# A change to a kernel

A Trainium2 kernel in raw Bass. Each change is traced through the code before it is run; then its result is given, and at the end why.

## The inputs

The reference program's inputs, by name, type and shape:

~~~text
x: float32 [6250, 256]
src: int32 [206250]
dst: int32 [206250]
edge_weight: float32 [206250]
L0_gnn_epsilon: float32 [1, 1]
L0_gnn_w1: float32 [512, 256]
L0_gnn_b1: float32 [512]
L0_gnn_g1: float32 [512]
L0_gnn_beta1: float32 [512]
L0_gnn_w2: float32 [256, 512]
L0_gnn_b2: float32 [256]
L0_gnn_g2: float32 [256]
L0_gnn_beta2: float32 [256]
L0_ffn_Wr: float32 [256, 8]
L0_ffn_br: float32 [8]
L0_ffn_ln_g: float32 [8, 256]
L0_ffn_ln_b: float32 [8, 256]
L0_ffn_W1: float32 [8, 256, 1024]
L0_ffn_b1: float32 [8, 1024]
L0_ffn_W2: float32 [8, 1024, 256]
L0_ffn_b2: float32 [8, 256]
~~~

## The kernel

This version passes the check below. Parts that the changes do not touch are left out, as marked.

~~~python
from contextlib import ExitStack
import concourse.bass as bass
from concourse import mybir
P = 128
F32 = mybir.dt.float32
I32 = mybir.dt.int32
ALU = mybir.AluOpType
ACT = mybir.ActivationFunctionType
AX_X = mybir.AxisListType.X
DVE = mybir.EngineType.DVE
LN_EPS = 1e-5
RING = 16
HALF = RING // 2
SELS = 4
GROUP = 7
ROUTED = 2
class Chain:
    def __init__(self, eng, sem):
        self.eng, self.sem, self.n, self.loop = eng, sem, 0, None
    def value(self):
        if self.loop is None:
            return self.n
        i, start, per = self.loop
        return i * per + self.n
    def __call__(self, ins):
        self.n += 1
        ins.then_inc(self.sem, 1)
        self.eng.wait_ge(self.sem, self.value())
    def enter(self, i, per):
        self.loop = (i, self.n, per)
    def leave(self, passes):
        _, start, per = self.loop
        assert self.n - start == per, (self.n - start, per)
        self.n, self.loop = start + per * passes, None
def gnn_moe(nc, x, src_rows, dst_rows, weight_rows, src_cols, dst_cols, weight_cols, epsilon,
            w1t, w2t, gnn_rows, g1t, beta1t, wr, br, ln_gt, ln_bt, expert_w1, expert_w2,
            expert_bias, consts, out):
    NODES, D = x.shape
    NT = NODES // P
    NG = NT // GROUP
# ... lines 41 to 53 stand in the diff
    slot_out = nc.dram_tensor("slot_outputs", (SLOT_TILES * P, D), F32, kind="Internal").ap()
    with ExitStack() as ctx:
        def sb(name, shape, dt=F32):
            return ctx.enter_context(nc.sbuf_tensor(name, shape, dt))
        def sem(name):
            return ctx.enter_context(nc.semaphore(name))
        region_a = sb("region_a", [P, E * DC * FF])
        region_b = sb("region_b", [P, E * FC * D])
        agg = sb("agg", [P, NT * D])
        const = sb("const", [P, 4 * P + 1])
        ident, before, iota, ones = (const[:, n * P:(n + 1) * P] for n in range(4))
        bank = [ctx.enter_context(nc.psum_tensor(f"bank{n}", [P, BOUND], F32)) for n in range(8)]
        xn = region_a[:, 0:NT * D]
        used = [0]
        def carve(n, dt=F32):
            at = used[0]
            used[0] += n
            assert used[0] <= E * FC * D
            view = region_b[:, at:at + n]
            return view if dt is F32 else view.bitcast(dt)
        w1_sb = sb("w1_sb", [P, DC * HID])
        w2_sb = sb("w2_sb", [P, HC * D])
        rows_sb = sb("rows_sb", [P, HID + 3 * D])
        b1_row, b2_row, g2_row, beta2_row = (rows_sb[:, a:b] for a, b in (
            (0, HID), (HID, HID + D), (HID + D, HID + 2 * D), (HID + 2 * D, HID + 3 * D)))
        small = sb("small", [P, 2 * HC + DC * E + E + 2 * E * DC + 1])
        at = 0
        views = []
        for width in (HC, HC, DC * E, E, E * DC, E * DC, 1):
            views.append(small[:, at:at + width])
            at += width
        g1_col, beta1_col, wr_sb, br_row, ln_g_col, ln_b_col, eps_col = views
        logits = sb("logits", [P, NT * E])
        share = sb("share", [P, ROUTED * NT])
# ... lines 88 to 96 stand in the diff
        staged = carve(RING, I32)
        border = carve(5 * P)
        border_rows = carve(3 * P)
        border_at = carve(1, I32)
# ... lines 101 to 120 stand in the diff
            at = used_agg[0]
            used_agg[0] += n
            assert used_agg[0] <= NT * D
            view = agg[:, at:at + n]
            return view if dt is F32 else view.bitcast(dt)
        x_in = carve_agg(2 * D).rearrange("p (r d) -> p r d", r=2)
        xt = carve_agg(2 * D).rearrange("p (r d) -> p r d", r=2)
        bias = carve_agg(2 * (FF + D)).rearrange("p (r d) -> p r d", r=2)
# ... lines 129 to 144 left out
        s_dstf = sem("dst_float_ready")
# ... lines 146 to 151 left out
        s_staged = sem("indices_staged")
        s_gather = [sem(f"gathered{n}") for n in range(RING)]
        s_select = sem("selection_ready")
        s_partial = sem("partial_sum_ready")
        s_added = sem("partial_sum_added")
        s_claimed = sem("slots_claimed")
# ... lines 158 to 166 stand in the diff
        s_z1, s_z1t, s_a1, s_m2, s_h2 = (sem(n) for n in ("z1_ready", "z1_turned", "act1_ready", "product2_ready", "product2_taken"))
        s_y, s_yt, s_yc, s_lg, s_lt = (sem(n) for n in ("y_ready", "y_turned", "y_copied", "logits_ready", "logits_taken"))
        s_shift, s_exp, s_both, s_count, s_routed = (sem(n) for n in ("shifted_ready", "exponentials_ready", "choice_ready", "counts_ready", "routing_ready"))
        s_row = sem("row_tile_staged")
        s_sent = [sem(f"rows_sent{k}") for k in range(GROUP)]
        s_wait = sem("pool_waited")
        s_settle = sem("dve_settled")
# ... lines 174 to 176 left out
        s_xt, s_xs, s_f1, s_hb, s_ht, s_ge, s_f2, s_ys = (sem(n) for n in (
# ... lines 178 to 184 left out
        s_sum = sem("sum_ready")
        s_out = sem("out_stored")
        block = ctx.enter_context(nc.Block())
        def group_rows(dram, g):
# ... lines 189 to 200 stand in the diff
            for g in range(NG):
                sp.wait_ge(s_xn, g + 1)
                sp.dma_start(group_rows(x_scratch, g), tiled(xn[:, g * GROUP * D:(g + 1) * GROUP * D])).then_inc(s_xn_stored, 16)
            params = ((w1_sb[:, :].rearrange("p (c n) -> p c n", c=DC), w1t.rearrange("(c p) n -> p c n", p=P)),
                      (w2_sb[:, :].rearrange("p (c n) -> p c n", c=HC), w2t.rearrange("(c p) n -> p c n", p=P)),
                      (rows_sb[:, :], gnn_rows.to_broadcast([P, HID + 3 * D])), (g1_col, g1t), (beta1_col, beta1t),
                      (wr_sb.rearrange("p (c n) -> p c n", c=DC), wr.rearrange("(c p) n -> p c n", p=P)),
                      (br_row, br.to_broadcast([P, E])), (ln_g_col, ln_gt), (ln_b_col, ln_bt),
                      (eps_col, epsilon.to_broadcast([P, 1])))
            for dst, src in params:
                sp.dma_start(dst, src).then_inc(s_param, 16)
# ... lines 212 to 234 stand in the diff
            def load_rows(j, r):
                sp.dma_start(x_in[:, r, :], slot_in[bass.ds(j * P, P), :]).then_inc(s_xin[r], 16)
# ... lines 237 to 260 stand in the diff
            with sp.Fori(0, NG - 1) as g:
                sp.wait_ge(s_sum, (g + 1) * GROUP)
                sp.dma_start(group_rows(out, g), tiled(x1_group)).then_inc(s_out, 16)
                sp.wait_ge(s_out, (g + 1) * 16)
                load_x1(g + 1)
            sp.wait_ge(s_sum, NT)
            sp.dma_start(group_rows(out, NG - 1), tiled(x1_group)).then_inc(s_out, 16)
            sp.wait_ge(s_out, 16 * NG)
        @block.scalar
        def _(act):
            for g in range(NG):
# ... lines 272 to 309 stand in the diff
                for half in range(2):
                    act.wait_ge(s_ht, j * 2 + half + 1)
                    nc.scalar.activation(hid_t[:, half * BOUND:(half + 1) * BOUND], bank[half][:, :], ACT.Gelu).then_inc(s_ge, 1)
            with act.Fori(0, PAIRS) as i:
# ... lines 314 to 317 left out
            def stage(g, first):
                if not first:
                    act.wait_ge(s_sum, g * GROUP)
                nc.scalar.copy(slot_stage.rearrange("p (c k) -> p c k", c=ROUTED),
                               place[:, :].rearrange("p (c t) -> p c t", c=ROUTED)[:, :, bass.ds(g * GROUP, GROUP)]).then_inc(s_idx, 1)
# ... lines 323 to 326 left out
        def _(pool):
            nc.gpsimd.memset(zeros[:, :], 0.0).then_inc(s_zero, 1)
            pool.wait_ge(s_border_at, 1)
            for n, rows in enumerate((src_rows, dst_rows, weight_rows)):
                dst = border_rows[:, n * P:(n + 1) * P]
                pool.indirect_dma_start(dst[0:NT - 1, :] if n == 2 else dst[0:NT - 1, :].bitcast(I32), None, rows,
                                        bass.IndirectOffsetOnAxis(ap=border_at[0:NT - 1, :], axis=0)).then_inc(s_border_rows, 16)
            pool.wait_ge(s_xn_stored, 16 * NG)
# ... lines 335 to 344 left out
            with pool.Fori(0, NG) as g:
                for k in range(GROUP):
                    pool.wait_ge(s_row, g * GROUP + k + 1)
                    pool.sem_inc(s_wait, 1)
                    for c in range(ROUTED):
                        at = place_stage[:, c * GROUP + k:c * GROUP + k + 1]
                        pool.indirect_dma_start(slot_in, bass.IndirectOffsetOnAxis(ap=at, axis=0), row_stage[:, k, :], None).then_inc(s_sent[k], 16)
            for r in range(2):
                pool.wait_ge(s_y_stored[r], 16 * ((SLOT_TILES + 1 - r) // 2))
            def fetch(g, first):
                pool.wait_ge(s_idx, g + 1)
                for k in range(GROUP):
                    if not first:
                        pool.wait_ge(s_sum, g * GROUP + k + 1 - GROUP)
                    pool.sem_inc(s_wait, 1)
                    for c, dst in enumerate((first_y, second_y)):
                        at = slot_stage[:, c * GROUP + k:c * GROUP + k + 1]
                        pool.indirect_dma_start(dst[:, k, :], None, slot_out, bass.IndirectOffsetOnAxis(ap=at, axis=0)).then_inc(s_pair[k], 16)
# ... lines 363 to 366 left out
        def _(pe):
            pe.sem_inc(s_partial, RING)
            pe.wait_ge(s_const, 16)
            pe.wait_ge(s_dstf, 1)
            CH = ET // 4
            for n in range(4):
                nc.tensor.matmul(bank[n][:, 0:CH], ones[0:1, :], dstf[0:1, n * CH:(n + 1) * CH], start=True, stop=True).then_inc(s_bcast, 1)
# ... lines 374 to 431 stand in the diff
            pe.wait_ge(s_weights, 32 * E)
            def turn_rows(j, r, m):
                pe.wait_ge(s_xin[r], m * 16 + 16)
                for c in range(DC):
                    ins = nc.tensor.transpose(bank[4][:, c * P:(c + 1) * P], x_in[:, r, c * P:(c + 1) * P], ident)
                ins.then_inc(s_xt, 1)
            def up(j, r, e):
                pe.wait_ge(s_xs, j + 1)
                for half in range(2):
                    for c in range(DC):
                        w = w1_all[:, bass.ds(e * (DC * FF) + (c * FF + half * BOUND), BOUND)]
                        ins = nc.tensor.matmul(bank[2 + half][:, :], xt[:, r, c * P:(c + 1) * P], w, start=(c == 0), stop=(c == DC - 1))
                    ins.then_inc(s_f1, 1)
            def turn_hidden(j):
                for half in range(2):
                    pe.wait_ge(s_hb, j * 2 + half + 1)
                    for c in range(4):
                        at = half * BOUND + c * P
                        ins = nc.tensor.transpose(bank[half][:, c * P:(c + 1) * P], hid[:, at:at + P], ident)
                    ins.then_inc(s_ht, 1)
            def down(j, e):
                for c in range(FC):
# ... lines 454 to 456 left out
                    ins = nc.tensor.matmul(bank[5][:, 0:D], hid_t[:, c * P:(c + 1) * P], w, start=(c == 0), stop=(c == FC - 1))
                ins.then_inc(s_f2, 1)
# ... lines 459 to 461 left out
            turn_rows(1, 1, 0)
            def slot_tile(j, r, m, e, e_next):
                turn_hidden(j)
                if e_next is not None:
                    up(j + 1, 1 - r, e_next)
                if m is not None:
                    turn_rows(j + 2, r, m + 1)
                if m is None:
                    pe.wait_ge(s_ys, j)
                down(j, e)
            with pe.Fori(0, PAIRS) as i:
                _, e = nc.values_load_multi_w_load_instructions(tile_expert[0:1, bass.ds(i * 2, 4)], engines=[mybir.EngineType.PE], min_val=0, max_val=E - 1)
                for r in range(2):
                    slot_tile(i * 2 + r, r, i, e[r], e[r + 1])
            for j in range(2 * PAIRS, SLOT_TILES):
                e = [pe.value_load(tile_expert[0:1, n:n + 1], min_val=0, max_val=E - 1) for n in range(j, min(j + 2, SLOT_TILES))] + [None]
                slot_tile(j, j % 2, j // 2 if j + 2 < SLOT_TILES else None, e[0], e[1])
        @block.vector
        def _(dve):
# ... lines 481 to 497 stand in the diff
            border_of = const[0:NT - 1, 4 * P:4 * P + 1]
            chain(dve.tensor_scalar(junk, lo_f[0:NT - 1, :], border_of, None, ALU.is_lt))
            chain(dve.tensor_reduce(cnt, junk, AX_X, ALU.add))
            dve.tensor_scalar(dead, cnt, 0.5, 65536.0, ALU.is_lt, ALU.mult)
            dve.tensor_scalar(border_at[0:NT - 1, :], cnt, -1.0, 0.0, ALU.add, ALU.max).then_inc(s_border_at, 1)
            dve.wait_ge(s_border_rows, 48)
            chain(dve.tensor_scalar(base, border_of, -128.0, None, ALU.mult))
            dve.tensor_copy(border[0:NT - 1, 0:P], border_rows[0:NT - 1, 0:P].bitcast(I32))
            dve.tensor_copy(border[0:NT - 1, 2 * P:3 * P], border_rows[0:NT - 1, 2 * P:3 * P])
            chain(dve.tensor_scalar(base, base, dead, None, ALU.add))
            dve.tensor_scalar(border[0:NT - 1, P:2 * P], border_rows[0:NT - 1, P:2 * P].bitcast(I32), base, None, ALU.add).then_inc(s_border_in, 1)
# ... lines 509 to 518 stand in the diff
                for k in range(GROUP):
                    t = g * GROUP + k
                    ins = dve.bn_stats(stats[:, k * 6:k * 6 + 6], xn[:, t * D:(t + 1) * D])
                chain(ins)
                for k in range(GROUP):
                    ins = dve.bn_aggr(moments[:, 2 * k:2 * k + 2], stats[:, k * 6:k * 6 + 6])
                chain(ins)
                dve.tensor_scalar(moments[:, 1::2], moments[:, 1::2], LN_EPS, None, ALU.add).then_inc(s_sqrt_in, 1)
                dve.wait_ge(s_sqrt, g + 1)
                chain(dve.reciprocal(rstd[:, :], rstd[:, :]))
                for k in range(GROUP):
                    t = g * GROUP + k
                    ins = dve.tensor_scalar(xn[:, t * D:(t + 1) * D], xn[:, t * D:(t + 1) * D], moments[:, 2 * k:2 * k + 1],
                                            rstd[:, k:k + 1], ALU.subtract, ALU.mult)
                ins.then_inc(s_xn, 1)
            dve.sem_inc(s_plan, 1)
            def build_select(n, k):
                dve.tensor_scalar(select[:, k % SELS, :], iota, rel_sb[:, bass.ds(n, 1)], wgt_sb[:, bass.ds(n, 1)],
# ... lines 537 to 623 stand in the diff
            def over_experts(per_tok):
                return per_tok.rearrange("p (t e) -> p t e", e=1).to_broadcast([P, NT, E])
            def over_tokens(per_e):
                return per_e.rearrange("p (t e) -> p t e", t=1).to_broadcast([P, NT, E])
            top, total, key_top, denom = per_token
            chain(dve.tensor_reduce(top, te(logits[:, :]), AX_X, ALU.max))
            dve.tensor_tensor(te(work), te(logits[:, :]), over_experts(top), ALU.subtract).then_inc(s_shift, 1)
# ... lines 631 to 645 left out
            dve.tensor_tensor(both, onehot0, onehot1, ALU.add).then_inc(s_both, 1)
# ... lines 647 to 687 left out
            def stage_rows(g, first):
                for k in range(GROUP):
# ... lines 690 to 693 left out
                    dve.tensor_copy(row_stage[:, k, :], agg[:, bass.ds((g * GROUP + k) * D, D)]).then_inc(s_row, 1)
# ... lines 695 to 698 left out
            def scale_rows(j, r, e):
                dve.wait_ge(s_xt, j + 1)
                for c in range(DC):
                    at = bass.ds(e * DC + c, 1)
                    ins = dve.tensor_scalar(xt[:, r, c * P:(c + 1) * P], bank[4][:, c * P:(c + 1) * P], ln_g_col[:, at], ln_b_col[:, at], ALU.mult, ALU.add)
                ins.then_inc(s_xs, 1)
            def add_bias(j, r, m):
                dve.wait_ge(s_bias[r], m * 16 + 16)
                for half in range(2):
                    cols = slice(half * BOUND, (half + 1) * BOUND)
                    dve.wait_ge(s_f1, j * 2 + half + 1)
                    dve.tensor_tensor(hid[:, cols], bank[2 + half][:, :], bias[:, r, cols], ALU.add).then_inc(s_hb, 1)
            def take_output(j, r):
                dve.wait_ge(s_y_free, j + 1)
                dve.wait_ge(s_f2, j + 1)
                dve.tensor_tensor(y_sb[:, r, :], bank[5][:, 0:D], bias[:, r, FF:FF + D], ALU.add).then_inc(s_ys, 1)
            dve.sem_inc(s_y_free, 2)
            e0, e1 = (dve.value_load(tile_expert[0:1, n:n + 1], min_val=0, max_val=E - 1) for n in range(2))
            scale_rows(0, 0, e0)
            add_bias(0, 0, 0)
            scale_rows(1, 1, e1)
            def slot_tile(j, r, m, m_next, e_after):
                if m_next is not None:
                    add_bias(j + 1, 1 - r, m_next)
                if e_after is not None:
                    scale_rows(j + 2, r, e_after)
                take_output(j, r)
            with dve.Fori(0, PAIRS) as i:
                _, e = nc.values_load_multi_w_load_instructions(tile_expert[0:1, bass.ds(i * 2, 4)], engines=[DVE], min_val=0, max_val=E - 1)
# ... lines 728 to 732 left out
            with dve.Fori(0, NG) as g:
                dve.wait_ge(s_x1g, g * 16 + 16)
                for k in range(GROUP):
                    dve.wait_ge(s_pair[k], g * (16 * ROUTED) + 16 * ROUTED)
                    cols = slice(k * D, (k + 1) * D)
                    for c, y in enumerate((first_y, second_y)):
                        ins = dve.scalar_tensor_tensor(out=x1_group[:, cols], in0=y[:, k, :], scalar=share[:, bass.ds(g * GROUP + (c * NT + k), 1)],
                                                       in1=x1_group[:, cols], op0=ALU.mult, op1=ALU.add)
                        if c == 0:
                            ins.then_inc(s_half, 1)
                            dve.wait_ge(s_half, g * GROUP + k + 1)
                    ins.then_inc(s_sum, 1)
# ... lines 745 to 749 left out
    N, D = inp["x"].shape
# ... lines 751 to 754 left out
    tiles = -(-edges // (P * RING)) * RING
# ... lines 756 to 759 left out
    src, dst, wgt = rows(inp["src"], 0), rows(inp["dst"], nodes - 1), rows(inp["edge_weight"], 0)
# ... lines 761 to 784 left out
~~~

## The check

Each version is built for the chip and then run in the instruction-level simulator with its race detector on. The run must end, and the outputs must be finite and agree with the reference within bounds. A version can fail by a data race, a semaphore race, a deadlock, NaN or inf, wrong values, a read of memory that it has not written, or a refusal by the build. The simulator fills memory that was never written with NaN and refuses most reads of bytes that still belong to an earlier tile.

## Change 1, to the kernel above

~~~diff
--- before.py
+++ after.py
@@ -41,13 +41,14 @@
     ET = src_rows.shape[0]
     STEPS = ET + NT - 1
     PASSES = STEPS // RING
+    BORDER_PASSES = (NT - 1) // RING
     HID = w1t.shape[1]
     DC, HC = D // P, HID // P
     E, _, FF = expert_w1.shape
     FC = FF // P
     SLOT_TILES = (ROUTED * NODES + E * (P - 1)) // P
     BOUND = 512
-    assert ET % RING == 0 and STEPS % RING == 0 and NG * GROUP == NT and D == 256 and FF == 1024
+    assert ET % RING == 0 and (NT - 1) % RING == 0 and NG * GROUP == NT and D == 256 and FF == 1024
     x_scratch = nc.dram_tensor("normed_nodes", (NODES, D), F32, kind="Internal").ap()
     x1_scratch = nc.dram_tensor("after_gnn", (NODES, D), F32, kind="Internal").ap()
     slot_in = nc.dram_tensor("slot_inputs", (SLOT_TILES * P, D), F32, kind="Internal").ap()
@@ -88,9 +89,9 @@
         place = sb("place", [P, ROUTED * NT], I32)
         tile_expert = sb("tile_expert", [P, P], I32)
         zeros = sb("zeros", [P, D])
-        COLS = STEPS + 4
+        COLS = STEPS + RING
         src_sb, lo_sb = carve(COLS, I32), carve(COLS, I32)
-        rel_sb, wgt_sb, dstf = carve(COLS), carve(COLS), carve(COLS)
+        rel_sb, wgt_sb, dstf = carve(COLS), carve(COLS), carve(ET)
         dst_sb = carve(ET, I32)
         gathered = carve(RING * D).rearrange("p (r d) -> p r d", r=RING)
         select = carve(SELS * P).rearrange("p (r d) -> p r d", r=SELS)
@@ -101,20 +102,20 @@
         stats = carve(GROUP * 6)
         moments = carve(GROUP * 2)
         rstd = carve(GROUP)
+        at = NT * D
+        views = []
+        for width in (HID, HID, D, D, D, D, D, D, 6, 2, 1):
+            views.append(region_a[:, at:at + width])
+            at += width
+        hidden, act1t, h0, h0t, second, x_tile, normed, yt, n_stats, n_moments, n_rstd = views
+        assert at <= E * DC * FF
         used[0] = 0
-        x_group, hidden, second = carve(GROUP * D), carve(GROUP * HID), carve(GROUP * D)
-        normed = carve(GROUP * D)
-        h0 = carve(2 * D).rearrange("p (r d) -> p r d", r=2)
-        h0t = carve(2 * D).rearrange("p (r d) -> p r d", r=2)
-        act1t = carve(2 * HID).rearrange("p (r d) -> p r d", r=2)
-        yt = carve(2 * D).rearrange("p (r d) -> p r d", r=2)
-        g_stats, g_moments, g_rstd = carve(GROUP * 6), carve(GROUP * 2), carve(GROUP)
         scores, onehot0, onehot1, both, work, running, other = (carve(NT * E) for _ in range(7))
         per_token = [carve(NT) for _ in range(4)]
         ahead = [carve(E) for _ in range(5)]
         ends = carve(P * E)
         expert_f = carve(P)
-        row_stage = second.rearrange("p (k d) -> p k d", k=GROUP)
+        row_stage = carve(GROUP * D).rearrange("p (k d) -> p k d", k=GROUP)
         place_stage = carve(GROUP * ROUTED, I32)
         used_agg = [0]
         def carve_agg(n, dt=F32):
@@ -158,9 +159,9 @@
         s_param = sem("parameters_loaded")
         s_zero = sem("zero_tile_ready")
         s_cleared = sem("slots_cleared")
-        s_xg = sem("x_group_loaded")
-        s_xg_free = sem("x_group_used")
-        s_x1 = sem("x1_group_ready")
+        s_xg = sem("x_tile_loaded")
+        s_x1 = sem("x1_ready")
+        s_node = sem("node_layer_step")
         s_x1_stored = sem("x1_stored")
         s_h0, s_h0t, s_h0c, s_m1, s_h1 = (sem(n) for n in ("h0_ready", "h0_turned", "h0_copied", "product1_ready", "product1_taken"))
         s_var, s_dev = sem("group_variance_ready"), sem("group_deviation_ready")
@@ -189,12 +190,12 @@
             return dram[bass.ds(g * (GROUP * P), GROUP * P), :].rearrange("(t p) d -> p t d", p=P)
         def tiled(view):
             return view.rearrange("p (t d) -> p t d", d=D)
-        PER_GROUP = 15
+        PER_TILE = 17
         LOOKED = 2
         PAIRS = (SLOT_TILES - LOOKED) // 2
         @block.sync
         def _(sp):
-            for src, dst in ((dst_cols, dst_sb[:, 0:ET]), (src_cols, src_sb[:, 0:ET]), (weight_cols, wgt_sb[:, 0:ET])):
+            for src, dst in ((dst_cols, dst_sb), (src_cols, src_sb[:, NT - 1:STEPS]), (weight_cols, wgt_sb[:, NT - 1:STEPS])):
                 sp.dma_start(dst, src).then_inc(s_edges, 16)
             sp.dma_start(const[:, :], consts).then_inc(s_const, 16)
             sp.dma_start(tiled(xn), x.rearrange("(t p) d -> p t d", p=P)).then_inc(s_x, 16)
@@ -212,23 +213,24 @@
             sp.wait_ge(s_zero, 1)
             sp.dma_start(slot_in.rearrange("(t p) d -> p t d", p=P),
                          zeros[:, :].rearrange("p (t d) -> p t d", t=1).to_broadcast([P, SLOT_TILES, D])).then_inc(s_cleared, 16)
-            sp.wait_ge(s_added, SELS + STEPS)
-            sp.dma_start(tiled(x_group), group_rows(x, 0)).then_inc(s_xg, 16)
-            with sp.Fori(0, NG - 1) as g:
-                sp.wait_ge(s_x1, g + 1)
-                sp.dma_start(group_rows(x1_scratch, g), tiled(x_group)).then_inc(s_x1_stored, 16)
-                sp.wait_ge(s_x1_stored, (g + 1) * 16)
-                sp.wait_ge(s_xg_free, g + 1)
-                sp.dma_start(tiled(x_group), group_rows(x, g + 1)).then_inc(s_xg, 16)
-            sp.wait_ge(s_x1, NG)
-            sp.dma_start(group_rows(x1_scratch, NG - 1), tiled(x_group)).then_inc(s_x1_stored, 16)
+            def node_rows(dram, t):
+                return dram[bass.ds(t * P, P), :]
+            sp.dma_start(x_tile, node_rows(x, 0)).then_inc(s_xg, 16)
+            with sp.Fori(0, NT - 1) as t:
+                sp.wait_ge(s_x1, t + 1)
+                sp.dma_start(node_rows(x1_scratch, t), x_tile).then_inc(s_x1_stored, 16)
+                sp.wait_ge(s_x1_stored, t * 16 + 16)
+                sp.wait_ge(s_y, t + 1)
+                sp.dma_start(x_tile, node_rows(x, t + 1)).then_inc(s_xg, 16)
+            sp.wait_ge(s_x1, NT)
+            sp.dma_start(node_rows(x1_scratch, NT - 1), x_tile).then_inc(s_x1_stored, 16)
             sp.wait_ge(s_routed, 1)
             for e in range(E):
                 sp.dma_start(w1_all[:, e * DC * FF:(e + 1) * DC * FF].rearrange("p (c n) -> p c n", c=DC),
                              expert_w1[e].rearrange("(c p) n -> p c n", p=P)).then_inc(s_weights, 16)
             for k in range(GROUP):
                 sp.wait_ge(s_sent[k], 16 * ROUTED * NG)
-            sp.wait_ge(s_x1_stored, 16 * NG)
+            sp.wait_ge(s_x1_stored, 16 * NT)
             for e in range(E):
                 sp.dma_start(w2_all[:, e * FC * D:(e + 1) * FC * D].rearrange("p (c n) -> p c n", c=FC),
                              expert_w2[e].rearrange("(c p) n -> p c n", p=P)).then_inc(s_weights, 16)
@@ -237,24 +239,30 @@
             def load_bias(j, r):
                 e = sp.value_load(tile_expert[0:1, bass.ds(j, 1)], min_val=0, max_val=E - 1)
                 sp.dma_start(bias[:, r, :], expert_bias[bass.ds(e, 1), :].to_broadcast([P, FF + D])).then_inc(s_bias[r], 16)
-            def slot_tile(j, r, m, more):
-                if more:
-                    sp.wait_ge(s_xt, j + 1)
-                    load_rows(j + LOOKED, r)
+            AHEAD = 2 * LOOKED
+            def slot_tile(j, r, m):
+                load_more = not isinstance(j, int) or j + AHEAD < SLOT_TILES
+                if load_more:
+                    sp.wait_ge(s_xt, j + LOOKED + 1)
+                    load_rows(j + AHEAD, r)
                 sp.wait_ge(s_ys, j + 1)
                 sp.dma_start(slot_out[bass.ds(j * P, P), :], y_sb[:, r, :]).then_inc(s_y_stored[r], 16)
-                if more:
+                if load_more or j + LOOKED < SLOT_TILES:
                     load_bias(j + LOOKED, r)
                 sp.wait_ge(s_y_stored[r], m * 16 + 16)
                 sp.sem_inc(s_y_free, 1)
             for j in range(LOOKED):
                 load_rows(j, j)
                 load_bias(j, j)
-            with sp.Fori(0, PAIRS) as i:
+            for j in range(LOOKED):
+                sp.wait_ge(s_xt, j + 1)
+                load_rows(j + LOOKED, j)
+            SP_PAIRS = (SLOT_TILES - AHEAD) // 2
+            with sp.Fori(0, SP_PAIRS) as i:
                 for r in range(2):
-                    slot_tile(i * 2 + r, r, i, True)
-            for j in range(2 * PAIRS, SLOT_TILES):
-                slot_tile(j, j % 2, j // 2, j + LOOKED < SLOT_TILES)
+                    slot_tile(i * 2 + r, r, i)
+            for j in range(2 * SP_PAIRS, SLOT_TILES):
+                slot_tile(j, j % 2, j // 2)
             def load_x1(g):
                 sp.dma_start(tiled(x1_group), group_rows(x1_scratch, g)).then_inc(s_x1g, 16)
             load_x1(0)
@@ -272,38 +280,56 @@
                 act.wait_ge(s_sqrt_in, g + 1)
                 nc.scalar.activation(rstd[:, :], moments[:, 1::2], ACT.Sqrt).then_inc(s_sqrt, 1)
             act.wait_ge(s_plan, 1)
-            with act.Fori(0, PASSES) as i:
+            act.wait_ge(s_param, 160)
+            def stage_indices(i, h, first=False):
+                if not first:
+                    act.wait_ge(s_partial, i * RING + (h + 1) * HALF)
+                nc.scalar.copy(staged[:, h * HALF:(h + 1) * HALF],
+                               src_sb[:, bass.ds(i * RING + h * HALF, HALF)]).then_inc(s_staged, 1)
+            def deviation(t, n):
+                act.wait_ge(s_var, t * 4 + n + 1)
+                nc.scalar.activation(n_rstd, n_moments[:, 1:2], ACT.Sqrt).then_inc(s_dev, 1)
+            def node_tile(t):
+                act.wait_ge(s_h0t, t + 1)
+                nc.scalar.copy(h0t, bank[4][:, 0:D]).then_inc(s_h0c, 1)
+                deviation(t, 0)
+                yield
+                act.wait_ge(s_z1t, t + 1)
+                for c in range(HC):
+                    ins = nc.scalar.activation(act1t[:, c * P:(c + 1) * P], bank[6][:, c * P:(c + 1) * P], ACT.Relu,
+                                               bias=beta1_col[:, c:c + 1], scale=g1_col[:, c:c + 1])
+                ins.then_inc(s_a1, 1)
+                deviation(t, 1)
+                deviation(t, 2)
+                act.wait_ge(s_yt, t + 1)
+                nc.scalar.copy(yt, bank[4][:, 0:D]).then_inc(s_yc, 1)
+                deviation(t, 3)
+                yield
+            for h in range(2):
+                stage_indices(0, h, True)
+            with act.Fori(0, BORDER_PASSES) as i:
                 for h in range(2):
-                    act.wait_ge(s_partial, i * RING + (h + 1) * HALF)
-                    nc.scalar.copy(staged[:, h * HALF:(h + 1) * HALF],
-                                   src_sb[:, bass.ds(i * RING + h * HALF, HALF)]).then_inc(s_staged, 1)
-            act.wait_ge(s_param, 160)
-            with act.Fori(0, NG) as g:
-                def deviation(n):
-                    act.wait_ge(s_var, g * 4 + n + 1)
-                    nc.scalar.activation(g_rstd, g_moments[:, 1::2], ACT.Sqrt).then_inc(s_dev, 1)
-                for k in range(GROUP):
-                    act.wait_ge(s_h0t, g * GROUP + k + 1)
-                    if k >= 2:
-                        act.wait_ge(s_m1, g * GROUP + k - 1)
-                    nc.scalar.copy(h0t[:, k % 2, :], bank[k % 2][:, 0:D]).then_inc(s_h0c, 1)
-                deviation(0)
-                for k in range(GROUP):
-                    act.wait_ge(s_z1t, g * GROUP + k + 1)
-                    if k >= 2:
-                        act.wait_ge(s_m2, g * GROUP + k - 1)
-                    for c in range(HC):
-                        ins = nc.scalar.activation(act1t[:, k % 2, c * P:(c + 1) * P], bank[4 + k % 2][:, c * P:(c + 1) * P], ACT.Relu,
-                                                   bias=beta1_col[:, c:c + 1], scale=g1_col[:, c:c + 1])
-                    ins.then_inc(s_a1, 1)
-                deviation(1)
-                deviation(2)
-                for k in range(GROUP):
-                    act.wait_ge(s_yt, g * GROUP + k + 1)
-                    if k >= 2:
-                        act.wait_ge(s_lg, g * GROUP + k - 1)
-                    nc.scalar.copy(yt[:, k % 2, :], bank[k % 2][:, 0:D]).then_inc(s_yc, 1)
-                deviation(3)
+                    stage_indices(i + 1, h)
+            tiles_done = act.alloc_register("tiles_done_act")
+            act.reg_mov(tiles_done, 0)
+            with act.Fori(BORDER_PASSES, PASSES) as i:
+                complete = act.value_load(lo_sb[0:1, bass.ds(i * RING, 1)], min_val=0, max_val=NT)
+                with act.If_lt(tiles_done, complete):
+                    part = node_tile(act.snap(tiles_done, min_val=0, max_val=NT - 1))
+                    for h in range(2):
+                        next(part)
+                        stage_indices(i + 1, h)
+                    for _ in part:
+                        pass
+                    act.reg_add(tiles_done, tiles_done, 1)
+                with act.Else():
+                    for h in range(2):
+                        stage_indices(i + 1, h)
+            with act.Fori(0, NT):
+                with act.If_lt(tiles_done, NT):
+                    for _ in node_tile(act.snap(tiles_done, min_val=0, max_val=NT - 1)):
+                        pass
+                    act.reg_add(tiles_done, tiles_done, 1)
             act.wait_ge(s_shift, 1)
             nc.scalar.activation(scores, work, ACT.Exp).then_inc(s_exp, 1)
             def slot_tile(j):
@@ -374,58 +400,64 @@
             pe.wait_ge(s_border_in, 1)
             for n in range(3):
                 nc.tensor.transpose(bank[4 + n][:, 0:NT - 1], border[0:NT - 1, n * P:(n + 1) * P], ident[0:NT - 1, 0:NT - 1]).then_inc(s_border_t, 1)
-            with pe.Fori(0, PASSES) as i:
+            def turn(dst, src, chunks):
+                for c in range(chunks):
+                    ins = nc.tensor.transpose(dst[:, c * P:(c + 1) * P], src[:, c * P:(c + 1) * P], ident)
+                return ins
+            def product(dst, left, right, chunks, n):
+                for c in range(chunks):
+                    ins = nc.tensor.matmul(dst, left[:, c * P:(c + 1) * P], right[:, c * n:(c + 1) * n], start=(c == 0), stop=(c == chunks - 1))
+                return ins
+            def sum_step(i, k):
+                pe.wait_ge(s_select, i * RING + k + 1)
+                pe.wait_ge(s_gather[k], i * 16 + 16)
+                pe.wait_ge(s_added, i * RING + k + 1)
+                nc.tensor.matmul(bank[k % SELS][:, 0:D], select[:, k % SELS, :], gathered[:, k, :], start=True, stop=True).then_inc(s_partial, 1)
+            def node_tile(t):
+                pe.wait_ge(s_h0, t + 1)
+                turn(bank[4], h0, DC).then_inc(s_h0t, 1)
+                yield
+                pe.wait_ge(s_h0c, t + 1)
+                product(bank[5][:, 0:HID], h0t, w1_sb, DC, HID).then_inc(s_m1, 1)
+                for _ in range(4):
+                    yield
+                pe.wait_ge(s_z1, t + 1)
+                turn(bank[6], hidden, HC).then_inc(s_z1t, 1)
+                for _ in range(2):
+                    yield
+                pe.wait_ge(s_a1, t + 1)
+                product(bank[7][:, 0:D], act1t, w2_sb, HC, D).then_inc(s_m2, 1)
+                for _ in range(7):
+                    yield
+                pe.wait_ge(s_y, t + 1)
+                turn(bank[4], normed, DC).then_inc(s_yt, 1)
+                yield
+                pe.wait_ge(s_yc, t + 1)
+                product(bank[5][:, 0:E], yt, wr_sb, DC, E).then_inc(s_lg, 1)
+            pe.wait_ge(s_param, 160)
+            with pe.Fori(0, BORDER_PASSES) as i:
                 for k in range(RING):
-                    pe.wait_ge(s_select, i * RING + k + 1)
-                    pe.wait_ge(s_gather[k], i * 16 + 16)
-                    pe.wait_ge(s_added, i * RING + k + 1)
-                    nc.tensor.matmul(bank[k % SELS][:, 0:D], select[:, k % SELS, :], gathered[:, k, :], start=True, stop=True).then_inc(s_partial, 1)
-            pe.wait_ge(s_param, 160)
-            with pe.Fori(0, NG) as g:
-                def turn(dst, src, chunks):
-                    for c in range(chunks):
-                        ins = nc.tensor.transpose(dst[:, c * P:(c + 1) * P], src[:, c * P:(c + 1) * P], ident)
-                    return ins
-                def product(dst, left, right, chunks, n):
-                    for c in range(chunks):
-                        ins = nc.tensor.matmul(dst, left[:, c * P:(c + 1) * P], right[:, c * n:(c + 1) * n], start=(c == 0), stop=(c == chunks - 1))
-                    return ins
-                for k in range(GROUP + 1):
-                    if k < GROUP:
-                        pe.wait_ge(s_h0, g * GROUP + k + 1)
-                        if k >= 2:
-                            pe.wait_ge(s_h0c, g * GROUP + k - 1)
-                        turn(bank[k % 2], h0[:, k % 2, :], DC).then_inc(s_h0t, 1)
-                    if k >= 1:
-                        n = k - 1
-                        pe.wait_ge(s_h0c, g * GROUP + n + 1)
-                        if n >= 2:
-                            pe.wait_ge(s_h1, g * GROUP + n - 1)
-                        product(bank[2 + n % 2][:, 0:HID], h0t[:, n % 2, :], w1_sb, DC, HID).then_inc(s_m1, 1)
-                for k in range(GROUP + 1):
-                    if k < GROUP:
-                        pe.wait_ge(s_z1, g * GROUP + k + 1)
-                        if k >= 2:
-                            pe.wait_ge(s_a1, g * GROUP + k - 1)
-                        turn(bank[4 + k % 2], hidden[:, k * HID:(k + 1) * HID], HC).then_inc(s_z1t, 1)
-                    if k >= 1:
-                        n = k - 1
-                        pe.wait_ge(s_a1, g * GROUP + n + 1)
-                        if n >= 2:
-                            pe.wait_ge(s_h2, g * GROUP + n - 1)
-                        product(bank[6 + n % 2][:, 0:D], act1t[:, n % 2, :], w2_sb, HC, D).then_inc(s_m2, 1)
-                for k in range(GROUP + 1):
-                    if k < GROUP:
-                        pe.wait_ge(s_y, g * GROUP + k + 1)
-                        if k >= 2:
-                            pe.wait_ge(s_yc, g * GROUP + k - 1)
-                        turn(bank[k % 2], normed[:, k * D:(k + 1) * D], DC).then_inc(s_yt, 1)
-                    if k >= 1:
-                        n = k - 1
-                        pe.wait_ge(s_yc, g * GROUP + n + 1)
-                        if n >= 2:
-                            pe.wait_ge(s_lt, g * GROUP + n - 1)
-                        product(bank[2 + n % 2][:, 0:E], yt[:, n % 2, :], wr_sb, DC, E).then_inc(s_lg, 1)
+                    sum_step(i, k)
+            tiles_done = pe.alloc_register("tiles_done_pe")
+            pe.reg_mov(tiles_done, 0)
+            with pe.Fori(BORDER_PASSES, PASSES) as i:
+                complete = pe.value_load(lo_sb[0:1, bass.ds(i * RING, 1)], min_val=0, max_val=NT)
+                with pe.If_lt(tiles_done, complete):
+                    part = node_tile(pe.snap(tiles_done, min_val=0, max_val=NT - 1))
+                    for k in range(RING):
+                        sum_step(i, k)
+                        next(part, None)
+                    for _ in part:
+                        pass
+                    pe.reg_add(tiles_done, tiles_done, 1)
+                with pe.Else():
+                    for k in range(RING):
+                        sum_step(i, k)
+            with pe.Fori(0, NT):
+                with pe.If_lt(tiles_done, NT):
+                    for _ in node_tile(pe.snap(tiles_done, min_val=0, max_val=NT - 1)):
+                        pass
+                    pe.reg_add(tiles_done, tiles_done, 1)
             pe.wait_ge(s_both, 1)
             nc.tensor.matmul(bank[0][:, 0:NT * E], before, both, start=True, stop=True).then_inc(s_count, 1)
             nc.tensor.matmul(bank[1][:, 0:NT * E], ones, both, start=True, stop=True).then_inc(s_count, 1)
@@ -481,17 +513,17 @@
             chain = Chain(dve, s_dve)
             GE = NT * E
             dve.wait_ge(s_edges, 48)
-            dve.tensor_copy(dstf[:, 0:ET], dst_sb[:, 0:ET]).then_inc(s_dstf, 1)
-            dve.memset(src_sb[:, ET:COLS], 0)
+            dve.tensor_copy(dstf, dst_sb).then_inc(s_dstf, 1)
+            dve.memset(src_sb[:, STEPS:COLS], 0)
             dve.memset(agg[:, :], 0.0)
             CH = ET // 4
             for n in range(4):
                 dve.wait_ge(s_bcast, n + 1)
-                chain(dve.tensor_copy(lo_sb[:, n * CH:(n + 1) * CH], bank[n][:, 0:CH]))
-            chain(dve.tensor_scalar(lo_sb[:, 0:ET], lo_sb[:, 0:ET], 7, None, ALU.arith_shift_right))
+                chain(dve.tensor_copy(lo_sb[:, NT - 1 + n * CH:NT - 1 + (n + 1) * CH], bank[n][:, 0:CH]))
+            chain(dve.tensor_scalar(lo_sb[:, NT - 1:STEPS], lo_sb[:, NT - 1:STEPS], 7, None, ALU.arith_shift_right))
             lo_f = gathered[:, 0:7, :].rearrange("p r d -> p (r d)")[:, 0:ET]
-            chain(dve.tensor_copy(lo_f, lo_sb[:, 0:ET]))
-            chain(dve.scalar_tensor_tensor(out=rel_sb[:, 0:ET], in0=lo_f, scalar=-128.0, in1=dstf[:, 0:ET], op0=ALU.mult, op1=ALU.add))
+            chain(dve.tensor_copy(lo_f, lo_sb[:, NT - 1:STEPS]))
+            chain(dve.scalar_tensor_tensor(out=rel_sb[:, NT - 1:STEPS], in0=lo_f, scalar=-128.0, in1=dstf, op0=ALU.mult, op1=ALU.add))
             junk = gathered[:, 7:14, :].rearrange("p r d -> p (r d)")[0:NT - 1, 0:ET]
             cnt, base, dead = (border[0:NT - 1, 3 * P + n:3 * P + n + 1] for n in range(3))
             dve.wait_ge(s_const, 16)
@@ -509,10 +541,10 @@
             dve.wait_ge(s_border_t, 3)
             dve.memset(rel_sb[:, STEPS:COLS], 0.0)
             dve.memset(wgt_sb[:, STEPS:COLS], 0.0)
-            dve.tensor_scalar(lo_sb[:, ET:STEPS], iota[:, 0:NT - 1], 1.0, None, ALU.add)
-            dve.tensor_copy(src_sb[:, ET:STEPS], bank[4][:, 0:NT - 1])
-            dve.tensor_copy(rel_sb[:, ET:STEPS], bank[5][:, 0:NT - 1])
-            chain(dve.tensor_copy(wgt_sb[:, ET:STEPS], bank[6][:, 0:NT - 1]))
+            dve.tensor_scalar(lo_sb[:, 0:NT - 1], iota[:, 0:NT - 1], 1.0, None, ALU.add)
+            dve.tensor_copy(src_sb[:, 0:NT - 1], bank[4][:, 0:NT - 1])
+            dve.tensor_copy(rel_sb[:, 0:NT - 1], bank[5][:, 0:NT - 1])
+            chain(dve.tensor_copy(wgt_sb[:, 0:NT - 1], bank[6][:, 0:NT - 1]))
             dve.sem_inc(s_added, SELS)
             dve.wait_ge(s_x, 16)
             for g in range(NG):
@@ -537,87 +569,90 @@
                                   ALU.is_equal, ALU.mult).then_inc(s_select, 1)
             for n in range(SELS - 1):
                 build_select(n, n)
-            with dve.Fori(0, PASSES) as i:
-                _, tiles = nc.values_load_multi_w_load_instructions(lo_sb[0:1, bass.ds(i * RING, RING)], engines=[DVE], min_val=0, max_val=NT - 1,
-                                                                    skip_runtime_bounds_check_because="node numbers are below the padded count")
+            def sum_step(i, k, tile):
+                dve.wait_ge(s_partial, i * RING + k + RING)
+                build_select(i * RING + k + SELS - 1, k + SELS - 1)
+                dve.wait_ge(s_added, i * RING + k + SELS)
+                dve.wait_ge(s_partial, i * RING + k + RING + 1)
+                rows = agg[:, bass.ds(tile * D, D)]
+                dve.tensor_tensor(rows, rows, bank[k % SELS][:, 0:D], ALU.add).then_inc(s_added, 1)
+            def node_tile(t):
+                own = Chain(dve, s_node)
+                own.enter(t, PER_TILE)
+                def moments_of(view):
+                    own(dve.bn_stats(n_stats, view))
+                    dve.sem_inc(s_settle, 1)
+                    own(dve.bn_aggr(n_moments, n_stats))
+                    dve.tensor_scalar(n_moments[:, 1:2], n_moments[:, 1:2], LN_EPS, None, ALU.add).then_inc(s_var, 1)
+                def normalise(dst, src, n):
+                    dve.wait_ge(s_dev, t * 4 + n + 1)
+                    own(dve.reciprocal(n_rstd, n_rstd))
+                    return dve.tensor_scalar(dst, src, n_moments[:, 0:1], n_rstd, ALU.subtract, ALU.mult)
+                cols = bass.ds(t * D, D)
+                dve.wait_ge(s_added, SELS)
+                dve.scalar_tensor_tensor(out=h0, in0=xn[:, cols], scalar=eps_col, in1=agg[:, cols], op0=ALU.mult, op1=ALU.add).then_inc(s_h0, 1)
+                for _ in range(3):
+                    yield
+                dve.wait_ge(s_m1, t + 1)
+                own(dve.tensor_tensor(hidden, bank[5][:, 0:HID], b1_row, ALU.add))
+                moments_of(hidden)
+                yield
+                normalise(hidden, hidden, 0).then_inc(s_z1, 1)
+                for _ in range(5):
+                    yield
+                dve.wait_ge(s_m2, t + 1)
+                own(dve.tensor_tensor(second, bank[7][:, 0:D], b2_row, ALU.add))
+                moments_of(second)
+                yield
+                own(normalise(second, second, 1))
+                own(dve.tensor_tensor(second, second, g2_row, ALU.mult))
+                yield
+                own(dve.tensor_tensor(second, second, beta2_row, ALU.add))
+                dve.wait_ge(s_xg, t * 16 + 16)
+                dve.scalar_tensor_tensor(out=x_tile, in0=second, scalar=0.0, in1=x_tile, op0=ALU.max, op1=ALU.add).then_inc(s_x1, 1)
+                yield
+                dve.wait_ge(s_x1, t + 1)
+                moments_of(x_tile)
+                yield
+                normalise(normed, x_tile, 2).then_inc(s_y, 1)
+                dve.wait_ge(s_y, t + 1)
+                moments_of(normed)
+                yield
+                yield
+                normalise(agg[:, cols], normed, 3)
+                dve.wait_ge(s_lg, t + 1)
+                dve.tensor_tensor(logits[:, bass.ds(t * E, E)], bank[5][:, 0:E], br_row, ALU.add).then_inc(s_lt, 1)
+                assert own.n == PER_TILE, own.n
+            def tiles_of(i):
+                return nc.values_load_multi_w_load_instructions(
+                    lo_sb[0:1, bass.ds(i * RING, RING)], engines=[DVE], min_val=0, max_val=NT - 1,
+                    skip_runtime_bounds_check_because="node numbers are below the padded count")[1]
+            dve.wait_ge(s_param, 160)
+            with dve.Fori(0, BORDER_PASSES) as i:
+                tiles = tiles_of(i)
                 for k in range(RING):
-                    dve.wait_ge(s_partial, i * RING + k + RING)
-                    build_select(i * RING + k + SELS - 1, k + SELS - 1)
-                    dve.wait_ge(s_added, i * RING + k + SELS)
-                    dve.wait_ge(s_partial, i * RING + k + RING + 1)
-                    rows = agg[:, bass.ds(tiles[k] * D, D)]
-                    dve.tensor_tensor(rows, rows, bank[k % SELS][:, 0:D], ALU.add).then_inc(s_added, 1)
+                    sum_step(i, k, tiles[k])
+            tiles_done = dve.alloc_register("tiles_done_dve")
+            dve.reg_mov(tiles_done, 0)
+            with dve.Fori(BORDER_PASSES, PASSES) as i:
+                tiles = tiles_of(i)
+                with dve.If_lt(tiles_done, tiles[0]):
+                    part = node_tile(dve.snap(tiles_done, min_val=0, max_val=NT - 1))
+                    for k in range(RING):
+                        sum_step(i, k, tiles[k])
+                        next(part, None)
+                    for _ in part:
+                        pass
+                    dve.reg_add(tiles_done, tiles_done, 1)
+                with dve.Else():
+                    for k in range(RING):
+                        sum_step(i, k, tiles[k])
             dve.wait_ge(s_added, SELS + STEPS)
-            dve.wait_ge(s_param, 160)
-            with dve.Fori(0, NG) as g:
-                chain.enter(g, PER_GROUP)
-                base_tile = g * GROUP
-                def settle():
-                    dve.sem_inc(s_settle, 1)
-                def node_stats(buf, width, n):
-                    for k in range(GROUP):
-                        ins = dve.bn_stats(g_stats[:, k * 6:k * 6 + 6], buf[:, k * width:(k + 1) * width])
-                    finish_stats(ins, n)
-                def finish_stats(ins, n):
-                    chain(ins)
-                    settle()
-                    for k in range(GROUP):
-                        ins = dve.bn_aggr(g_moments[:, 2 * k:2 * k + 2], g_stats[:, k * 6:k * 6 + 6])
-                    chain(ins)
-                    dve.tensor_scalar(g_moments[:, 1::2], g_moments[:, 1::2], LN_EPS, None, ALU.add).then_inc(s_var, 1)
-                    dve.wait_ge(s_dev, g * 4 + n + 1)
-                    chain(dve.reciprocal(g_rstd, g_rstd))
-                def normalise(dst, src, k):
-                    return dve.tensor_scalar(dst, src, g_moments[:, 2 * k:2 * k + 1], g_rstd[:, k:k + 1], ALU.subtract, ALU.mult)
-                for k in range(GROUP + 1):
-                    if k < GROUP:
-                        if k >= 2:
-                            dve.wait_ge(s_h0t, base_tile + k - 1)
-                        cols = bass.ds((base_tile + k) * D, D)
-                        dve.scalar_tensor_tensor(out=h0[:, k % 2, :], in0=xn[:, cols], scalar=eps_col, in1=agg[:, cols],
-                                                 op0=ALU.mult, op1=ALU.add).then_inc(s_h0, 1)
-                    if k >= 1:
-                        n = k - 1
-                        dve.wait_ge(s_m1, base_tile + n + 1)
-                        dve.tensor_tensor(hidden[:, n * HID:(n + 1) * HID], bank[2 + n % 2][:, 0:HID], b1_row, ALU.add).then_inc(s_h1, 1)
-                dve.wait_ge(s_h1, base_tile + GROUP)
-                node_stats(hidden, HID, 0)
-                for k in range(GROUP):
-                    cols = slice(k * HID, (k + 1) * HID)
-                    normalise(hidden[:, cols], hidden[:, cols], k).then_inc(s_z1, 1)
-                for k in range(GROUP):
-                    dve.wait_ge(s_m2, base_tile + k + 1)
-                    dve.tensor_tensor(second[:, k * D:(k + 1) * D], bank[6 + k % 2][:, 0:D], b2_row, ALU.add).then_inc(s_h2, 1)
-                dve.wait_ge(s_h2, base_tile + GROUP)
-                node_stats(second, D, 1)
-                for k in range(GROUP):
-                    cols = slice(k * D, (k + 1) * D)
-                    ins = normalise(second[:, cols], second[:, cols], k)
-                chain(ins)
-                def spread(row):
-                    return row.rearrange("p (t d) -> p t d", t=1).to_broadcast([P, GROUP, D])
-                chain(dve.tensor_tensor(tiled(second), tiled(second), spread(g2_row), ALU.mult))
-                chain(dve.tensor_tensor(tiled(second), tiled(second), spread(beta2_row), ALU.add))
-                dve.wait_ge(s_xg, g * 16 + 16)
-                dve.scalar_tensor_tensor(out=x_group, in0=second, scalar=0.0, in1=x_group, op0=ALU.max, op1=ALU.add).then_inc(s_x1, 1)
-                dve.wait_ge(s_x1, g + 1)
-                node_stats(x_group, D, 2)
-                for k in range(GROUP):
-                    cols = slice(k * D, (k + 1) * D)
-                    normalise(normed[:, cols], x_group[:, cols], k).then_inc(s_y, 1)
-                dve.wait_ge(s_y, base_tile + GROUP)
-                dve.sem_inc(s_xg_free, 1)
-                for k in range(GROUP):
-                    t = base_tile + k
-                    dve.bn_stats(g_stats[:, k * 6:k * 6 + 6], normed[:, k * D:(k + 1) * D])
-                    dve.wait_ge(s_lg, t + 1)
-                    ins = dve.tensor_tensor(logits[:, bass.ds(t * E, E)], bank[2 + k % 2][:, 0:E], br_row, ALU.add)
-                    ins.then_inc(s_lt, 1)
-                finish_stats(dve.engine_nop(), 3)
-                for k in range(GROUP):
-                    t = base_tile + k
-                    normalise(agg[:, bass.ds(t * D, D)], normed[:, k * D:(k + 1) * D], k)
-            chain.leave(NG)
+            with dve.Fori(0, NT):
+                with dve.If_lt(tiles_done, NT):
+                    for _ in node_tile(dve.snap(tiles_done, min_val=0, max_val=NT - 1)):
+                        pass
+                    dve.reg_add(tiles_done, tiles_done, 1)
             dve.wait_ge(s_lt, NT)
             def te(view):
                 return view.rearrange("p (t e) -> p t e", e=E)
~~~

### Trace

1. Hunks in order.
- Constants: `BORDER_PASSES`, new assert on `(NT - 1) % RING`.
- `COLS = STEPS + RING`; `dstf` shrinks to ET.
- Node buffers become one-tile views of `region_a` after `xn`; `row_stage` gets its own carve in `region_b`.
- Semaphores: `s_xg_free` goes, `s_node` comes.
- Sync: edges land at `NT - 1:STEPS`; x tiles move one at a time; slot rows are loaded `AHEAD = 4`.
- Scalar, tensor and vector: border passes first, then passes that interleave a node tile, then a remainder loop. Banks 0-3 hold edge sums, 4-7 the node layer.
- Vector setup: border columns at `0:NT - 1`.

2. Shapes. `NG * GROUP == NT` and `(NT - 1) % 16 == 0` are met by NT = 49: NG = 7, BORDER_PASSES = 3, STEPS = ET + 48. Region_b: five arrays of STEPS+4 plus one of ET become four of STEPS+16 plus two of ET, which is 4 columns fewer. Region_a is guarded by `assert at <= E * DC * FF`. With DC = 2, each expert owns 2048 columns there, and `xn` takes 12544.

3. Are the new columns written before use? `lo_sb[:, NT - 1:STEPS]` comes from banks 0-3, and 0:48 from iota + 1. The src, rel and wgt borders come from banks 4-6, and their tails STEPS:COLS are memset. The last `build_select` reads column STEPS+2; the last `stage_indices(PASSES, h)` reads src STEPS..STEPS+15. Both are inside COLS. The `lo_sb` tail is never read: the last load is `(PASSES - 1) * RING` plus 15. Closed.

4. Is agg tile t complete when h0 reads it? The guard is tiles_done < lo of the first column of pass i. Columns are sorted, so every main step for t lies before step 16i, and border steps are all in passes 0-2. `dve.wait_ge(s_added, SELS)` proves nothing. However, `sum_step(i, 0)` just before waits for `s_added >= 16i + 4`, which is 16i completed additions after the seed of 4. The remainder loop follows `wait_ge(s_added, SELS + STEPS)`. Closed.

5. Can the interleave deadlock? Number the slots 0..15 after each sum step.
- Vector: h0 at 0, hidden and stats at 3, z1 at 4, m2 at 9, x1 at 11, y at 13, lg at 15.
- Tensor: h0 turn at 0, m1 at 1, z1 turn at 5, m2 at 7, yt at 14, lg at 15.
- Scalar: h0t copy and deviation 0, then staging half 0, which needs `s_partial >= 16(i+1) + 8`, so sum steps 0-7. Then a1, deviations 1 and 2, yt and deviation 3, then staging half 1.

Tensor slot 7 waits for a1 after sum step 7 has been issued, so scalar can stage first. Vector slot 9 needs m2 from tensor slot 7. Tensor slot 14 needs y from vector slot 13, and vector sum 13 needs only tensor sum 13. Slot 15 has lg after sum 15 on both engines. Pass i indices were staged during pass i-1. No cycle.

6. Count for `PER_TILE`: hidden 1, stats 2, reciprocal 1, second 1, stats 2, reciprocal 1, normalise 1, mult 1, beta 1, stats 2, reciprocal 1, stats 2, reciprocal 1 = 17. The assert holds, and values t*17+n are contiguous across tiles.

7. Banks and single buffers. Bank 4: the second turn follows `s_h0c`; the next tile's turn follows `s_yc`. Bank 5: the lg product follows y; the next m1 product follows the next h0, issued on vector behind the logits addition. Banks 6 and 7 are gated through a1 and h0. `h0t`, `act1t` and `yt` are rewritten only after signals that follow the tensor reads. Border data in banks 4-6 is taken by vector before any h0. All in order.

8. Slot loading. With `ROUTED * NT = 98` and E = 8, SLOT_TILES is 105: SP_PAIRS = 50, tiles 0..99 in the loop, tail 100..104, and the last row load is tile 104. Load j+4 waits `s_xt >= j + 3`, so tile j+2, which shares the buffer, has been turned. Tensor turns j+2 before `down(j)`, so sync reaches `s_ys` afterwards without a cycle. `load_bias(j + 2)` still follows `s_ys >= j + 1`. Closed.

9. x_tile within the loop. Store t waits `s_x1 >= t + 1`; reload waits for `s_x1_stored >= 16(t+1)` and `s_y >= t + 1`. First trip 16, middle trip t = 24: 400, last trip t = 47: 768. These all order the reload against the store's read.

10. What guards the last store, t = 48? It is issued as `sp.dma_start(node_rows(x1_scratch, NT - 1), x_tile).then_inc(s_x1_stored, 16)`, which brings the semaphore to 784. The next lines are `sp.wait_ge(s_routed, 1)` and the loads into `w1_all[:, e * DC * FF:(e + 1) * DC * FF]`. The wait `sp.wait_ge(s_x1_stored, 16 * NT)` stands only after those loads, ahead of w2. In the old code `x_group` was carved from `region_b`, the w2 side, so the wait stood in the right place. Now `x_tile` is in `region_a`. With HID = 512 it is 12544 + 1024 + 768 = 14336..14591, inside expert 7's columns 14336..16383. The binding of `w1_all` to `region_a` is in left-out lines; its extent E*DC*FF matches that region.

11. Could `s_routed` imply the store? Vector's last DMA dependency here is `s_xg >= 784`, which implies stores 0..47. Its later printed waits never touch `s_x1_stored`. Some routing lines are not printed; no printed line links them to it. Is the queue enough? The Trainium skill's page "DMA: Bandwidth & Descriptors" says nothing orders DMAs across the 16 engines and that the completion semaphore is the ordering available. Both DMAs come from sync, which gives issue order. So the store's read of `x_tile` and the w1 load's write to the same bytes are unordered.

12. Other node buffers under w1: `yt` is read before `s_lg`, `normed` and `n_rstd` on vector before routing, `xn` stores long since awaited by the gathers. Only x_tile is exposed.

13. Weighing: the plan, counts and interleave hold. The unordered pair in step 10 exists on every schedule as a missing edge, though in time the store would usually be long finished, so values would likely be right. A detector based on ordering should report it. Forecast: a data race on `x_tile` between its last store and the first-layer expert weights.

Verdict before the run: it fails with a data race (chance of passing: 13 in 100).

### Result

The version failed with a data race.

~~~text
PsumBankConflict: PSUM bank conflict (core 0): PE WRITE(bank5) and the earlier DVE READ(bank5) both use PSUM bank 5, partitions 0-31, and nothing orders them: the earlier instruction is DVE instruction #5007 and engine PE is only synchronized with DVE instructions through #5006.
Prior Instruction I-4254 : DVE TensorTensor wait:S[down_ready]>=R[DVE_tmp_4209] out=[dt.float32@agg_set+5632:[[12544, 128], [1, 256]]] in=[dt.float32@bank5_set:[[512, 128], [1, 256]], dt.float32@agg_set+2048:[[12544, 128], [1, 256]]] op=AluOpType.add  update:S[down_biased]++1
Current Instruction I-1596 :  PE Matmult out=[dt.float32@bank5_set:[[512, 128], [1, 256]]] in=[dt.float32@region_b_set:R[PE_tmp_1594][[16384, 128], [1, 256]], dt.float32@agg_set+4608:[[12544, 128], [1, 128]]] start_tensor_calc=True stop_tensor_calc=False tile_size=(128, 128) tile_position=(0, 0) 
~~~

## Trying a fix

DVE #5007 is `take_output` reading bank 5; PE, at the first matmul of the next `down`, is synchronized only through #5006. For tiles with `m` set, `down(j)` has no `s_ys` wait. It formerly got one through `turn_rows(j + 2, ...)`: sync issued that load after `s_ys >= j`. With `AHEAD = 2 * LOOKED` in `load_rows(j + AHEAD, r)`, rows j+2 are requested during tile j-2, after only `s_ys >= j - 2`, so output j-1 may still be unread. PE must wait for `s_ys >= j` always; restoring the old load distance would undo the prefetch. The other expert banks keep their printed waits. The `s_x1_stored` wait is moved too, to before the w1 loads, which overwrite `x_tile`; this run reported no race there.

~~~diff
--- before.py
+++ after.py
@@ -225,4 +225,5 @@
             sp.wait_ge(s_x1, NT)
             sp.dma_start(node_rows(x1_scratch, NT - 1), x_tile).then_inc(s_x1_stored, 16)
+            sp.wait_ge(s_x1_stored, 16 * NT)
             sp.wait_ge(s_routed, 1)
             for e in range(E):
@@ -231,5 +232,4 @@
             for k in range(GROUP):
                 sp.wait_ge(s_sent[k], 16 * ROUTED * NG)
-            sp.wait_ge(s_x1_stored, 16 * NT)
             for e in range(E):
                 sp.dma_start(w2_all[:, e * FC * D:(e + 1) * FC * D].rearrange("p (c n) -> p c n", c=FC),
@@ -499,6 +499,5 @@
                 if m is not None:
                     turn_rows(j + 2, r, m + 1)
-                if m is None:
-                    pe.wait_ge(s_ys, j)
+                pe.wait_ge(s_ys, j)
                 down(j, e)
             with pe.Fori(0, PAIRS) as i:
~~~

Before `down(j)`, `s_ys >= j` covers the reads of outputs 0 to j-1; tile 0 waits for 0. No cycle arises: vector needs only `up(j)` and `turn_rows(j + 1, ...)` before output j-1, and both precede `down(j - 1)` on PE. The moved store wait counts 784, from DMAs already issued. No count or space changes. The remaining risk is a later fault in the expert loop or left-out lines, which the stop may have hidden. Chance of passing: 90 in 100.

The patched version passed the check.

The run bears out that an unconditional `s_ys >= j` cures the bank fault, and the patch leaves `load_rows(j + AHEAD, r)` as it was; the patched version was not run on a chip. The moved store wait was not tested alone; "which overwrite `x_tile`" guesses at the left-out binding of `w1_all`. It delays the w1 loads until the store lands. "keep their printed waits" fails for `bank[0]` and `bank[1]`, because no printed line makes tensor wait for the Gelu reads of them. "needs only" omits `s_f2`, `s_y_free` and `s_bias`.

## Why change 1 failed

The Trainium skill's page "PSUM — Partial Sum Buffer" gives the rule: TensorE writing while VectorE reads one bank and quadrant raises `PSUM_COLLISION` and can corrupt the read. Before change 1 the wait on `s_xin[r]` in `turn_rows` protected `down` indirectly; the newest vector signal left to tensor is `s_xs`, one instruction too early.

The trace in hindsight. The outcome was reached by a wrong cause. Step 13 forecast "a data race on `x_tile`"; the check stopped on bank 5 instead. Step 8 ended "Closed" after testing row buffers and cycles, without asking which wait had protected bank 5; step 7 covered bank 5 only for the node layer. Recounted figures in steps 2, 4, 5, 6, 8 and 9 agree. The overlap in step 10 does not need HID = 512: w1 loads that fill `region_a` cover `x_tile` at any HID, if `w1_all` is bound there. The failing run reached the expert loop, past those loads, with no report on that pair. Within one ring a later write comes after an earlier read, and left-out lines may order the pair too. So "are unordered" in step 11 and "exists on every schedule" in step 13 claim more than the printed lines show. Whether a chip would suffer from it is unsettled.

To carry over. When a change issues a load earlier, list what its completion used to imply for other engines, and check that each PSUM bank or buffer rewritten behind that load is still ordered after its last reader, by a direct wait or by a chain of waits.
